# A change to a kernel

A Trainium2 kernel in raw Bass. Each change is traced through the code before it is run; then its result is given, and at the end why.

## The inputs

From the reference program:

~~~python
kernel_name = 'mk_adj_resnorm_d2_adj_r2_87d675'
~~~

The reference program's inputs, by name, type and shape:

~~~text
x: float32 [8, 1024, 128]
adj: int32 [1024, 1024]
L0_gnn_Wq: float32 [128, 128]
L0_gnn_bq: float32 [128]
L0_gnn_Wk: float32 [128, 128]
L0_gnn_bk: float32 [128]
L0_gnn_Wv: float32 [128, 128]
L0_gnn_bv: float32 [128]
L0_gnn_Wo: float32 [128, 128]
L0_gnn_bo: float32 [128]
L0_gnn_gamma: float32 [128]
L0_gnn_beta: float32 [128]
L1_gnn_W: float32 [128, 128]
L1_gnn_a: float32 [256, 1]
~~~

## The kernel

This version passes the check below. Parts that the changes do not touch are left out, as marked.

~~~python
import math
from contextlib import ExitStack
import numpy as np
import concourse.bass as bass
from concourse import mybir
F32 = mybir.dt.float32
F32R = mybir.dt.float32r
BF16 = mybir.dt.bfloat16
U8 = mybir.dt.uint8
I32 = mybir.dt.int32
ALU = mybir.AluOpType
ACT = mybir.ActivationFunctionType
AX = mybir.AxisListType
P = 128
HEADS = 4
SCORE_CLIP = 10.0
NEG_SLOPE = 0.2
LN_EPS = 1e-5
NEG_BIG = -1e30
def build(nc, x, adj, Wq, bq, Wk, bk, Wv, bv, Wo, bo, gamma, beta, W1, a1, out):
    B, N, F = x.shape
    assert F == P and N % P == 0
    NT = N // P
    DH = F // HEADS
    HALF = 512
    NH = N // HALF
    Q = 4
    NQ = N // Q
    assert NT * Q == DH and NT == 8
    SCALE = 1.0 / math.sqrt(DH)
    LO = float(np.exp(np.float32(-SCORE_CLIP)))
    HI = float(np.exp(np.float32(SCORE_CLIP)))
# ... lines 33 to 39 stand in the diff
        def sem(name):
            return ctx.enter_context(nc.semaphore(name))
        ident = sb("ident", [P, P])
# ... lines 43 to 49 stand in the diff
        bias_col = sb("bias_col", [P, 2])
        rows = sb("rows", [P, 4, F])
        a_sb = sb("a_sb", [P, 2])
        wa = sb("wa", [P, 2])
        eps_col = sb("eps_col", [P, 1])
        clip_t = sb("clip_t", [P, NT, N])
        keep_t = sb("keep_t", [P, NT, N], U8)
        bias_n = sb("bias_n", [P, NT, N], BF16)
        x_sb = sb("x_sb", [P, NT, F])
        xT = sb("xT", [P, N])
        k_st = sb("k_st", [P, HEADS, N], F32R)
        q_st = sb("q_st", [P, HEADS, N], F32R)
        v_sb = sb("v_sb", [P, NT, F])
# ... lines 63 to 71 stand in the diff
        mean = sb("mean", [P, NT])
        f_var = sb("f_var", [P, NT])
        ln_var = sb("ln_var", [P, NT])
        rstd_col = sb("rstd_col", [P, NT])
        sd_col = sb("sd_col", [P, NT, 2])
        row_max = sb("row_max", [P, NT])
        m_col = sb("m_col", [P, NT])
        u_cols = sb("u_cols", [P, 2, NT])
        d_slope = sb("d_slope", [P, NT])
        m_tmp = sb("m_tmp", [P, NT])
        den = sb("den", [P, NT])
        q_hi = u_sb[:, 0, :].bitcast(F32R)
        q_lo = u_sb[:, 1, :].bitcast(F32R)
        k_hi = u_sb[:, 2, :].bitcast(F32R)
        k_lo = u_sb[:, 3, :].bitcast(F32R)
# ... lines 87 to 113 stand in the diff
        wT_ps = sem("wT_ps")
        wT_ready = sem("wT_ready")
        wa_ps = sem("wa_ps")
# ... lines 117 to 124 left out
        lo_ready = sem("lo_ready")
        v_ready = sem("v_ready")
        stacked = sem("stacked")
        scores_ready = sem("scores_ready")
        exp_ready = sem("exp_ready")
        probs_ready = sem("probs_ready")
        u_ready = sem("u_ready")
        u_saved = sem("u_saved")
        sums_done = sem("sums_done")
# ... lines 134 to 139 stand in the diff
        var_ready = sem("var_ready")
        rstd_ready = sem("rstd_ready")
        act_chain = sem("act_chain")
        dve_chain = sem("dve_chain")
        x1_ready = sem("x1_ready")
        x1T_ps = sem("x1T_ps")
        x1T_ready = sem("x1T_ready")
# ... lines 147 to 149 left out
        sd_ready = sem("sd_ready")
        wh_ready = sem("wh_ready")
        m_ready = sem("m_ready")
        mrow_ps = sem("mrow_ps")
        slope_ready = sem("slope_ready")
        shifted = sem("shifted")
        exp1_ready = sem("exp1_ready")
        probs1_ready = sem("probs1_ready")
        h_ps = sem("h_ps")
# ... lines 159 to 169 stand in the diff
            sp.dma_start(u_sb[:].bitcast(I32), adj.rearrange("(t p) c -> p t c", p=P)
                         ).then_inc(adj_loaded, 16)
            for n, w in enumerate((Wq, Wk, Wv, Wo, W1)):
                sp.dma_start(w_nat[:, n, :], w).then_inc(w_loaded, 16)
            for n, b in enumerate((bq, bk)):
# ... lines 175 to 192 left out
            def batch(i, last):
                if not last:
                    sp.wait_ge(xb_ready, i * 2 + 2)
                    sp.dma_start(x_sb[:], x[bass.ds(i + 1, 1)].rearrange("a (t p) f -> p (a t) f", p=P)
                                 ).then_inc(x_loaded, 16)
                    stack(i + 1)
                sp.wait_ge(out_ready, i + 1)
                sp.dma_start(out[bass.ds(i, 1)].rearrange("a (t p) f -> p (a t) f", p=P),
                             out_sb.rearrange("p (t f) -> p t f", f=F)).then_inc(out_stored, 16)
            stack(0)
            with sp.Fori(0, B - 1) as i:
                batch(i, False)
            batch(B - 1, True)
            sp.wait_ge(out_stored, 16 * B + 16)
        @block.gpsimd
# ... lines 208 to 214 stand in the diff
            pool.memset(eps_col[:], LN_EPS).then_inc(consts, 1)
            pool.wait_ge(memsets, 5)
            pool.memset(one_hot[:, DH - 1:DH], 1.0).then_inc(consts, 1)
# ... lines 218 to 224 stand in the diff
            for h in range(HEADS):
                pool.wait_ge(consts, 6 + h)
                pool.memset(quad_first[h * DH:h * DH + 1, :], 1.0).then_inc(consts, 1)
# ... lines 228 to 234 stand in the diff
                                       ).then_inc(xb_ready, 1)
            with pool.Fori(0, B) as i:
                batch(i)
# ... lines 238 to 252 stand in the diff
                act.activation(xT[:], ps[0][:], ACT.Copy).then_inc(xT_ready, 1)
            def high_parts(i):
                act.wait_ge(q_ps, i + 1)
# ... lines 256 to 289 stand in the diff
                def exp1(t):
                    act.wait_ge(shifted, i * NT + t + 1)
                    act.activation(e_sb[:, t % E_SLOTS, :], e_sb[:, t % E_SLOTS, :], ACT.Exp
                                   ).then_inc(exp1_ready, 1)
                for t in range(NT):
                    if t >= E_SLOTS:
                        act.wait_ge(probs1_ready, i * NT + t - E_SLOTS + 1)
                    act.activation(e_sb[:, t % E_SLOTS, :], ps[0][:], ACT.Identity,
                                   bias=d_slope[:, t:t + 1]).then_inc(slope_ready, 1)
# ... lines 299 to 315 stand in the diff
            pe.wait_ge(w_loaded, 12 * 16)
            for n in range(5):
                mm = pe.transpose(ps_u[:, n * F:(n + 1) * F], w_nat[:, n, :], ident[:])
            mm.then_inc(wT_ps, 1)
            for t in range(NT):
# ... lines 321 to 323 left out
                for m in range(2):
                    dst = ps[m][:].bitcast(BF16)
# ... lines 326 to 334 left out
            def queries_keys(i):
# ... lines 336 to 338 left out
                mm.then_inc(xT_ps, 1)
                pe.wait_ge(xT_ready, i + 1)
                for n, (dst, done) in enumerate(((ps[1], q_ps), (ps[0], k_ps))):
                    for half in range(NH):
                        s = slice(half * HALF, (half + 1) * HALF)
                        mm = pe.matmul(dst[:, s], w_t[:, n, :], xT[:, s], start=True, stop=True)
                    mm.then_inc(done, 1)
            def values(i):
                for t in range(NT):
# ... lines 348 to 381 stand in the diff
                            mm = pe.matmul(ps_sum[h * DH:(h + 1) * DH, 0:NQ],
                                           one_hot[:, DH - 1 - k:2 * DH - 1 - k],
# ... lines 384 to 431 stand in the diff
                    mm = pe.matmul(ps[1][:, t * P:(t + 1) * P], x1T[:, t * P:(t + 1) * P], w_nat[:, 4, :],
                                   start=True, stop=True)
# ... lines 434 to 478 stand in the diff
            dve.wait_ge(adj_loaded, 16)
            for t in range(NT):
                a_t = u_sb[:, t, :].bitcast(I32)
# ... lines 482 to 491 left out
                for m, dst, a, b, op1 in ((0, clip_t, HI, LO, ALU.max), (1, keep_t, 255.0, 0.0, ALU.add)):
                    dve.tensor_scalar(dst[:, :, q],
                                      ps[m][:].bitcast(BF16)[:, 0:N].rearrange("p (c q) -> p c q", q=P),
                                      a, b, ALU.mult, op1).then_inc(adj_used, 1)
            dve.wait_ge(wa_ps, 1)
            dve.tensor_copy(wa[:], ps_small[:, 0:2]).then_inc(wa_ready, 1)
            def low_parts(i):
                for n, (src, hi, lo) in enumerate(((ps[1], q_hi, q_lo), (ps[0], k_hi, k_lo))):
                    dve.wait_ge(hi_ready, i * 2 + n + 1)
                    dve.scalar_tensor_tensor(out=lo, in0=src[:], scalar=bias_col[:, n:n + 1],
                                             in1=hi.bitcast(F32), op0=ALU.add, op1=ALU.subtract
                                             ).then_inc(lo_ready, 1)
            def values(i):
# ... lines 505 to 598 stand in the diff
                def mask1(t):
                    dve.wait_ge(exp1_ready, i * NT + t + 1)
                    dve.tensor_tensor(p_sb[:, t, :], e_sb[:, t % E_SLOTS, :], keep_t[:, t, :], ALU.min
                                      ).then_inc(probs1_ready, 1)
                for t in range(NT):
                    dve.wait_ge(slope_ready, i * NT + t + 1)
                    dve.scalar_tensor_tensor(out=e_sb[:, t % E_SLOTS, :], in0=ps[1][:],
                                             scalar=sd_col[:, t, 1:2], in1=e_sb[:, t % E_SLOTS, :],
                                             op0=ALU.add, op1=ALU.max).then_inc(shifted, 1)
# ... lines 608 to 635 stand in the diff
    import numpy as _np
    import concourse.bacc as _bacc
# ... lines 638 to 641 left out
    for name in _INS:
        a = _np.ascontiguousarray(inputs[name])
        arrays[f"in_{name}"] = a
        args.append(nc.dram_tensor(f"in_{name}", a.shape, _mybir.dt.from_np(a.dtype),
                                   kind="ExternalInput").ap())
    shape = tuple(inputs["x"].shape)
    args.append(nc.dram_tensor("out_dram", shape, _mybir.dt.from_np(_np.dtype("float32")),
# ... lines 649 to 652 left out
~~~

## The check

Each version is built for the chip and then run in the instruction-level simulator with its race detector on. The run must end, and the outputs must be finite and agree with the reference within bounds. A version can fail by a data race, a semaphore race, a deadlock, NaN or inf, wrong values, a read of memory that it has not written, or a refusal by the build. The simulator fills memory that was never written with NaN and refuses most reads of bytes that still belong to an earlier tile.

## Change 1, to the kernel above

~~~diff
--- before.py
+++ after.py
@@ -33,7 +33,11 @@
     E_SLOTS = 3
     LAG = 2
     P_SLOTS = 2 * HEADS
+    SEL_ROWS = NT * Q * P // N
+    EARLY = 4
     STACKS = 8 * HEADS
+    GROUPS = ((0, 1), (2, 3), (4, 5), (6, 7))
+    last_of = {g[-1]: n for n, g in enumerate(GROUPS)}
     with ExitStack() as ctx:
         def sb(name, shape, dt=F32):
             return ctx.enter_context(nc.sbuf_tensor(name, shape, dt))
@@ -43,7 +47,7 @@
         ident_bf = sb("ident_bf", [P, P], BF16)
         ones32 = sb("ones32", [P, DH])
         one_hot = sb("one_hot", [P, 2 * DH - 1])
-        sel = sb("sel", [P, NT * Q, P], BF16)
+        sel = sb("sel", [P, NT * Q, P], F32R)
         quad_first = sb("quad_first", [P, 1])
         w_nat = sb("w_nat", [P, 5, F])
         w_t = sb("w_t", [P, 5, F])
@@ -63,9 +67,7 @@
         e_sb = sb("e_sb", [P, E_SLOTS, N])
         p_sb = sb("p_sb", [P, P_SLOTS, N])
         u_sb = sb("u_sb", [P, NT, N])
-        r_sb = sb("r_sb", [P, NQ])
-        r_rest = sb("r_rest", [P, 2, NQ])
-        r_part = sb("r_part", [P, 3, NQ], BF16)
+        r_part = sb("r_part", [P, 2, NQ], F32R)
         x1 = sb("x1", [P, NT, F])
         stats = sb("stats", [P, NT, 6])
         halves = sb("halves", [P, 4, NT])
@@ -87,27 +89,29 @@
         adj_bf = [p_sb[:, n, 0:N // 2].bitcast(BF16) for n in range(2)]
         x1T = u_sb[:, 4, :]
         wh = u_sb[:, 5, :]
-        ctxT = p_sb[:, 0, :]
+        r_sb = e_sb[:, 0, 0:NQ]
+        parts = [p_sb[:, n, :] for n in (0, 6, 7, 0)]
         y0 = p_sb[:, 1, :]
         xb = p_sb[:, 2, :]
         z0 = p_sb[:, 3, :]
         x_beta = p_sb[:, 4, :]
         g0 = p_sb[:, 5, :]
-        hT = e_sb[:, 0, :]
-        den_sb = e_sb[:, 1, :]
-        h1 = p_sb[:, 0, :]
-        h_neg = p_sb[:, 1, :]
-        h_exp = p_sb[:, 2, :]
-        z1 = p_sb[:, 3, :]
-        out_sb = u_sb[:, 5, :]
+        hT = u_sb[:, 4, :]
+        h_exp = u_sb[:, 5, :]
+        h1 = u_sb[:, 6, :]
+        den_sb = u_sb[:, 7, :]
+        z1 = u_sb[:, 7, :]
+        out_sb = u_sb[:, 7, :]
         ps = [ctx.enter_context(nc.psum_tensor(f"ps{n}", [P, N], F32)) for n in range(2)]
         ps_u = ctx.enter_context(nc.psum_tensor("ps_u", [P, N], F32))
-        ps_sum = ctx.enter_context(nc.psum_tensor("ps_sum", [P, HALF], F32))
-        ps_small = ctx.enter_context(nc.psum_tensor("ps_small", [P, HALF], F32))
+        ps_rest = ctx.enter_context(nc.psum_tensor("ps_rest", [P, N], F32))
+        ps_sum = ps_rest[:, 0:HALF]
+        ps_small = ps_rest[:, HALF:N]
         w_loaded = sem("w_loaded")
         adj_loaded = sem("adj_loaded")
         memsets = sem("memsets")
         consts = sem("consts")
+        sel_ready = sem("sel_ready")
         adj_cmp = sem("adj_cmp")
         adj_ps = sem("adj_ps")
         adj_used = sem("adj_used")
@@ -134,6 +138,7 @@
         r_split = sem("r_split")
         r_ps = sem("r_ps")
         u_scaled = sem("u_scaled")
+        projected = sem("projected")
         added = sem("added")
         o_ps = sem("o_ps")
         xb_ready = sem("xb_ready")
@@ -159,11 +164,20 @@
         hT_ready = sem("hT_ready")
         den_ready = sem("den_ready")
         hp_ps = sem("hp_ps")
-        neg_ready = sem("neg_ready")
+        den_inv = sem("den_inv")
+        h1_ready = sem("h1_ready")
         elu_exp = sem("elu_exp")
         out_ready = sem("out_ready")
         out_stored = sem("out_stored")
+        ADDS = sum(len(g) - 1 for g in GROUPS) + 1
         DVE_CHAIN = 24
+        ACT_CHAIN = 4
+        def adds_before(j):
+            return sum(1 for g in GROUPS for c in g[1:] if c < j)
+        TAIL_PE = {5: "turn"}
+        TAIL_ACT = {3: "save", 5: "divide", 7: "elu", 17: "rstd"}
+        TAIL_DVE = {3: "den", 4: "inverse", 7: "residual", 9: "elu", 11: "stats0", 13: "stats1",
+                    15: "variance", 19: "out0", 21: "out1"}
         block = ctx.enter_context(nc.Block())
         @block.sync
         def _(sp):
@@ -208,7 +222,7 @@
         def _(pool):
             pool.memset(ident[:], 0.0).then_inc(memsets, 1)
             pool.memset(ident_bf[:], 0.0).then_inc(memsets, 1)
-            pool.memset(sel[:], 0.0).then_inc(memsets, 1)
+            pool.memset(p_sb[:, 2:2 + SEL_ROWS, :], 0.0).then_inc(memsets, 1)
             pool.memset(quad_first[:], 0.0).then_inc(memsets, 1)
             pool.memset(one_hot[:], 0.0).then_inc(memsets, 1)
             pool.memset(ones32[:], 1.0).then_inc(consts, 1)
@@ -218,7 +232,7 @@
             for m in (ident, ident_bf):
                 pool.affine_select(out=m[:], in_=m[:], compare_op=ALU.not_equal, fill=1.0, base=0,
                                    pattern=[[-1, P]], channel_multiplier=1).then_inc(consts, 1)
-            sel_v = sel[:].rearrange("p k (h d) -> p k h d", h=HEADS)
+            sel_v = p_sb[:, 2:2 + SEL_ROWS, :].rearrange("p a (k h d) -> p (a k) h d", h=HEADS, d=DH)
             pool.affine_select(out=sel_v, in_=sel_v, compare_op=ALU.not_equal, fill=1.0, base=0,
                                pattern=[[-1, NT * Q], [-DH, HEADS], [0, DH]], channel_multiplier=1
                                ).then_inc(consts, 1)
@@ -228,7 +242,7 @@
             pool.wait_ge(w_loaded, 12 * 16)
             def batch(i):
                 pool.wait_ge(x_loaded, i * 16 + 16)
-                pool.wait_ge(sums_done, i * NT + NT)
+                pool.wait_ge(u_ready, (i + 1) * NT * NH)
                 for dst, row in ((xb, 1), (x_beta, 3)):
                     pool.tensor_tensor(dst.rearrange("p (t f) -> p t f", f=F), x_sb[:],
                                        rows[:, row:row + 1, :].broadcast_to([P, NT, F]), ALU.add
@@ -238,15 +252,19 @@
         @block.scalar
         def _(act):
             act.preload_act_table_set("natural_log_exp_and_others")
+            act.wait_ge(consts, 10)
+            act.activation(sel[:].rearrange("p k m -> p (k m)"),
+                           p_sb[:, 2:2 + SEL_ROWS, :].rearrange("p a c -> p (a c)"), ACT.Copy
+                           ).then_inc(sel_ready, 1)
             act.wait_ge(wT_ps, 1)
             act.activation(w_t[:, 0:4, :].rearrange("p a f -> p (a f)"), ps_u[:, 0:4 * F], ACT.Copy
                            ).then_inc(wT_ready, 1)
             act.activation(w_t[:, 4, :], ps_u[:, 4 * F:5 * F], ACT.Copy).then_inc(wT_ready, 1)
-            def rstd_of(i, k):
+            def rstd_of(i, k, step):
                 act.wait_ge(var_ready, i * 3 + k + 1)
                 act.activation(ln_var[:], f_var[:], ACT.Ln, bias=eps_col[:], scale=1.0 / F
                                ).then_inc(act_chain, 1)
-                act.wait_ge(act_chain, i * 3 + k + 1)
+                act.wait_ge(act_chain, i * ACT_CHAIN + step)
                 act.activation(rstd_col[:], ln_var[:], ACT.Exp, scale=-0.5).then_inc(rstd_ready, 1)
             def save_xT(i):
                 act.wait_ge(xT_ps, i + 1)
@@ -256,34 +274,47 @@
                 act.activation(q_hi, ps[1][:], ACT.Identity, bias=bias_col[:, 0:1]).then_inc(hi_ready, 1)
                 act.wait_ge(k_ps, i + 1)
                 act.activation(k_hi, ps[0][:], ACT.Identity, bias=bias_col[:, 1:2]).then_inc(hi_ready, 1)
-            def batch(i, last):
+            def first_layer(i, tail):
                 def save_u(j, half):
                     act.wait_ge(u_ready, i * NT * NH + j * NH + half + 1)
-                    if j == 0 and half == 0:
-                        act.wait_ge(stacked, i * STACKS * 16 + STACKS * 16)
-                        act.wait_ge(out_stored, i * 16 + 16)
+                    if half == 0:
+                        if j == 0:
+                            act.wait_ge(stacked, i * STACKS * 16 + STACKS * 16)
+                        elif j == 5 and tail:
+                            act.wait_ge(out_ready, i)
+                        elif j == NT - 1:
+                            act.wait_ge(out_stored, i * 16 + 16)
                     act.activation(u_sb[:, j, half * HALF:(half + 1) * HALF],
                                    ps_u[:, half * HALF:(half + 1) * HALF], ACT.Copy).then_inc(u_saved, 1)
+                for g in range(NT * HEADS):
+                    act.wait_ge(scores_ready, i * NT * HEADS + g + 1)
+                    if g >= E_SLOTS:
+                        act.wait_ge(probs_ready, i * NT * HEADS + g - E_SLOTS + 1)
+                    elif tail:
+                        act.wait_ge(probs1_ready, i * NT - (NT - 1 - g) % E_SLOTS)
+                    act.activation(e_sb[:, g % E_SLOTS, :], ps[g % 2][:], ACT.Exp, scale=SCALE
+                                   ).then_inc(exp_ready, 1)
+                    if tail and g in TAIL_ACT:
+                        second_end(i - 1, TAIL_ACT[g])
+                    j, half = divmod(g - 2 * HEADS - LAG + 1, HEADS)
+                    if j >= 0 and half < NH:
+                        save_u(j, half)
+                saved = max(0, NT * HEADS - 2 * HEADS - LAG + 1)
                 for j in range(NT):
-                    for h in range(HEADS):
-                        g = j * HEADS + h
-                        act.wait_ge(scores_ready, i * NT * HEADS + g + 1)
-                        if g >= E_SLOTS:
-                            act.wait_ge(probs_ready, i * NT * HEADS + g - E_SLOTS + 1)
-                        act.activation(e_sb[:, g % E_SLOTS, :], ps[g % 2][:], ACT.Exp, scale=SCALE
-                                       ).then_inc(exp_ready, 1)
-                        if j and h >= 2:
-                            save_u(j - 1, h - 2)
-                save_u(NT - 1, 0)
-                save_u(NT - 1, 1)
+                    for half in range(NH):
+                        if j * HEADS + half >= saved:
+                            save_u(j, half)
+            def layers(i, last):
                 if not last:
                     save_xT(i + 1)
-                rstd_of(i, 0)
+                rstd_of(i, 0, 1)
                 if not last:
                     high_parts(i + 1)
-                rstd_of(i, 1)
-                act.wait_ge(x1T_ps, i + 1)
-                act.activation(x1T, ps_u[:], ACT.Copy).then_inc(x1T_ready, 1)
+                rstd_of(i, 1, 2)
+                for half in range(NH):
+                    s = slice(half * HALF, (half + 1) * HALF)
+                    act.wait_ge(x1T_ps, i * 2 + half + 1)
+                    act.activation(x1T[:, s], ps_u[:, s], ACT.Copy).then_inc(x1T_ready, 1)
                 act.wait_ge(wh_ps, i + 1)
                 act.activation(wh, ps[1][:], ACT.Copy).then_inc(wh_ready, 1)
                 act.wait_ge(mrow_ps, i * 2 + 1)
@@ -299,17 +330,33 @@
                     if t:
                         exp1(t - 1)
                 exp1(NT - 1)
-                act.wait_ge(h_ps, i + 1)
-                act.wait_ge(probs1_ready, i * NT + NT)
-                act.activation(hT, ps_u[:], ACT.Copy).then_inc(hT_ready, 1)
-                act.wait_ge(neg_ready, i + 1)
-                act.activation(h_exp, h_neg, ACT.Exp).then_inc(elu_exp, 1)
-                rstd_of(i, 2)
+            def second_end(i, step):
+                if step == "save":
+                    act.wait_ge(h_ps, i * 2 + 2)
+                    act.activation(hT, ps_u[:], ACT.Copy).then_inc(hT_ready, 1)
+                elif step == "divide":
+                    act.wait_ge(hp_ps, i + 1)
+                    act.wait_ge(den_inv, i + 1)
+                    for t in range(NT):
+                        ins = act.activation(h1[:, t * P:(t + 1) * P], ps_u[:, t * P:(t + 1) * P],
+                                             ACT.Identity, scale=den[:, t:t + 1])
+                    ins.then_inc(h1_ready, 1)
+                elif step == "elu":
+                    act.wait_ge(h1_ready, i + 1)
+                    act.activation(h_exp, h1, ACT.Relu, scale=-1.0).then_inc(act_chain, 1)
+                    act.wait_ge(act_chain, i * ACT_CHAIN + 3)
+                    act.activation(h_exp, h_exp, ACT.Exp, scale=-1.0).then_inc(elu_exp, 1)
+                elif step == "rstd":
+                    rstd_of(i, 2, 4)
             save_xT(0)
             high_parts(0)
+            first_layer(0, False)
             with act.Fori(0, B - 1) as i:
-                batch(i, False)
-            batch(B - 1, True)
+                layers(i, False)
+                first_layer(i + 1, True)
+            layers(B - 1, True)
+            for step in TAIL_ACT.values():
+                second_end(B - 1, step)
         @block.tensor
         def _(pe):
             pe.wait_ge(consts, 10)
@@ -348,34 +395,42 @@
                     mm = pe.matmul(ps_u[:, t * P:(t + 1) * P], xT[:, t * P:(t + 1) * P], w_t[:, 2, :],
                                    start=True, stop=True)
                 mm.then_inc(v_ps, 1)
-            def batch(i, last):
-                def scores(j, h):
-                    g = j * HEADS + h
-                    if g < 2:
+            def scores(i, j, h, tail):
+                g = j * HEADS + h
+                if g == 0:
+                    if tail:
+                        pe.wait_ge(slope_ready, i * NT)
+                    else:
                         pe.wait_ge(lo_ready, i * 2 + 2)
-                        pe.wait_ge(stacked, i * STACKS * 16 + STACKS * 16)
-                    else:
-                        pe.wait_ge(exp_ready, i * NT * HEADS + g - 1)
-                    for half in range(NH):
-                        s = slice(half * HALF, (half + 1) * HALF)
-                        mm = pe.matmul(ps[g % 2][:, s], k_st[:, h, j * P:(j + 1) * P], q_st[:, h, s],
-                                       start=True, stop=True)
-                    mm.then_inc(scores_ready, 1)
+                    pe.wait_ge(stacked, i * STACKS * 16 + STACKS * 16)
+                elif g == 1:
+                    if tail:
+                        pe.wait_ge(shifted, i * NT)
+                else:
+                    pe.wait_ge(exp_ready, i * NT * HEADS + g - 1)
+                for half in range(NH):
+                    s = slice(half * HALF, (half + 1) * HALF)
+                    mm = pe.matmul(ps[g % 2][:, s], k_st[:, h, j * P:(j + 1) * P], q_st[:, h, s],
+                                   start=True, stop=True)
+                mm.then_inc(scores_ready, 1)
+            def first_layer(i, tail):
                 def probs(j, h):
                     return p_sb[:, (j * HEADS + h) % P_SLOTS, :]
                 def times_v(j, half):
-                    if half == 0:
-                        pe.wait_ge(probs_ready, i * NT * HEADS + (j + 1) * HEADS)
                     if j:
                         pe.wait_ge(u_saved, i * NT * NH + (j - 1) * NH + half + 1)
-                    else:
+                    elif half == 0:
                         pe.wait_ge(v_ready, i + 1)
+                        if tail:
+                            pe.wait_ge(h1_ready, i)
                     s = slice(half * HALF, (half + 1) * HALF)
                     for h in range(HEADS):
                         d = slice(h * DH, (h + 1) * DH)
                         mm = pe.matmul(ps_u[d, s], v_sb[:, j, d], probs(j, h)[:, s], start=True, stop=True)
                     mm.then_inc(u_ready, 1)
                 def sums(j, quarters):
+                    if quarters[0] == 0:
+                        pe.wait_ge(probs_ready, i * NT * HEADS + (j + 1) * HEADS)
                     for c in quarters:
                         k = j * Q + c
                         for h in range(HEADS):
@@ -384,48 +439,67 @@
                                            probs(j, h)[:, c * NQ:(c + 1) * NQ],
                                            start=(k == 0), stop=(k == NT * Q - 1),
                                            skip_group_check=True)
-                    if c == Q - 1:
+                    if k == NT * Q - 1:
                         mm.then_inc(sums_done, 1)
-                for g in range(NT * HEADS + HEADS + LAG):
+                for g in range(EARLY if tail else 0, NT * HEADS + HEADS + LAG):
                     if g < NT * HEADS:
-                        scores(g // HEADS, g % HEADS)
+                        scores(i, g // HEADS, g % HEADS, tail)
+                    if tail and g in TAIL_PE:
+                        second_end(i - 1)
                     j, piece = divmod(g - HEADS - LAG, HEADS)
                     if j >= 0 and piece < 2:
-                        times_v(j, piece)
+                        sums(j, (2 * piece, 2 * piece + 1))
                     elif j >= 0:
-                        sums(j, (2 * piece - 4, 2 * piece - 3))
+                        times_v(j, piece - 2)
+            def layers(i, last):
+                def project(n, half):
+                    j = GROUPS[n][-1]
+                    final = n == len(GROUPS) - 1
+                    if half == 0 and n == 0:
+                        pe.wait_ge(u_saved, (i + 1) * NT * NH)
+                    if half == 0 or final:
+                        pe.wait_ge(added, i * ADDS + adds_before(j + 1) + (half if final else 0))
+                    for t in range(half * NT // 2, (half + 1) * NT // 2):
+                        mm = pe.matmul(ps_u[:, t * P:(t + 1) * P], parts[n][:, t * P:(t + 1) * P],
+                                       w_t[:, 3, :], start=(n == 0), stop=final, skip_group_check=True)
+                    if n == 0 and half == 1:
+                        mm.then_inc(projected, 1)
+                    if final:
+                        mm.then_inc(o_ps, 1)
                 pe.wait_ge(r_split, i + 1)
+                pe.wait_ge(sel_ready, 1)
                 pe.wait_ge(exp_ready, (i + 1) * NT * HEADS)
+                todo = []
                 for j in range(NT):
                     if j >= 2:
                         pe.wait_ge(u_scaled, i * NT + j - 1)
                     for c in range(Q):
-                        for n in range(3):
+                        for n in range(2):
                             mm = pe.matmul(ps[j % 2][:, c * NQ:(c + 1) * NQ], sel[:, j * Q + c, :],
-                                           r_part[:, n, :], start=(n == 0), stop=(n == 2))
+                                           r_part[:, n, :], start=(n == 0), stop=(n == 1))
                     mm.then_inc(r_ps, 1)
-                pe.wait_ge(added, (i + 1) * (NT - 1))
-                pe.wait_ge(u_saved, (i + 1) * NT * NH)
-                for t in range(NT):
-                    mm = pe.matmul(ps_u[:, t * P:(t + 1) * P], ctxT[:, t * P:(t + 1) * P], w_t[:, 3, :],
-                                   start=True, stop=True)
-                mm.then_inc(o_ps, 1)
+                    for n, half in ((n, half) for n in range(len(GROUPS) - 1) for half in range(2)):
+                        if j == min(GROUPS[n][-1] + 2 + half, NT - 1):
+                            project(n, half)
+                project(len(GROUPS) - 1, 0)
+                project(len(GROUPS) - 1, 1)
                 if not last:
                     queries_keys(i + 1)
-                pe.wait_ge(x1_ready, i + 1)
-                for t in range(NT):
-                    mm = pe.transpose(ps_u[:, t * P:(t + 1) * P], x1[:, t, :], ident[:])
-                mm.then_inc(x1T_ps, 1)
-                pe.wait_ge(x1T_ready, i + 1)
-                if not last:
-                    pe.wait_ge(lo_ready, i * 2 + 4)
                 for half in range(NH):
+                    pe.wait_ge(x1_ready, i * 2 + half + 1)
+                    for t in range(half * NT // 2, (half + 1) * NT // 2):
+                        mm = pe.transpose(ps_u[:, t * P:(t + 1) * P], x1[:, t, :], ident[:])
+                    mm.then_inc(x1T_ps, 1)
+                for half in range(NH):
+                    pe.wait_ge(x1T_ready, i * 2 + half + 1)
                     s = slice(half * HALF, (half + 1) * HALF)
-                    mm = pe.matmul(ps[0][:, s], wa[:, 1:2].broadcast_to([P, P]), x1T[:, s],
+                    mm = pe.matmul(ps_rest[:, s], wa[:, 1:2].broadcast_to([P, P]), x1T[:, s],
                                    start=True, stop=True)
                 mm.then_inc(drow_ps, 1)
-                for t in range(NT):
-                    mm = pe.matmul(ps_small[:, 2 * t:2 * t + 2], x1T[:, t * P:(t + 1) * P], wa[:],
+                if not last:
+                    pe.wait_ge(lo_ready, i * 2 + 4)
+                for t in range(NT):
+                    mm = pe.matmul(ps[0][:, 2 * t:2 * t + 2], x1T[:, t * P:(t + 1) * P], wa[:],
                                    start=True, stop=True)
                 mm.then_inc(sd_ps, 1)
                 for t in range(NT):
@@ -434,45 +508,57 @@
                 mm.then_inc(wh_ps, 1)
                 if not last:
                     values(i + 1)
-                pe.wait_ge(m_ready, i + 1)
                 pe.wait_ge(wh_ready, i + 1)
-                for n, dst in ((1, ps[0]), (0, ps[1])):
-                    for t in range(NT):
-                        mm = pe.matmul(dst[:, t * P:(t + 1) * P],
-                                       u_cols[:, n, t:t + 1].broadcast_to([P, P]),
-                                       ident[:], start=True, stop=True)
-                    mm.then_inc(mrow_ps, 1)
+                for half in range(NH):
+                    pe.wait_ge(m_ready, i * 2 + half + 1)
+                    for n, dst in ((1, ps[0]), (0, ps[1])):
+                        for t in range(half * NT // 2, (half + 1) * NT // 2):
+                            mm = pe.transpose(dst[:, t * P:(t + 1) * P],
+                                              u_cols[:, n, t:t + 1].broadcast_to([P, P]), ident[:])
+                        if half:
+                            mm.then_inc(mrow_ps, 1)
                 if not last:
                     pe.wait_ge(v_ready, i + 2)
-                for t in range(NT):
+                def sums1(group):
+                    for half in range(NH):
+                        s = slice(half * HALF, (half + 1) * HALF)
+                        for c in range(4):
+                            mm = pe.matmul((ps_sum, ps_small)[half][c * DH:(c + 1) * DH, :], ones32[:],
+                                           p_sb[:, 4 * group + c, s], start=(group == 0),
+                                           stop=(group == 1), skip_group_check=True)
+                    mm.then_inc(h_ps, 1)
+                for t in range(NT):
+                    if t == NT - 1 and not last:
+                        for g in range(2):
+                            scores(i + 1, 0, g, True)
                     pe.wait_ge(probs1_ready, i * NT + t + 1)
                     for half in range(NH):
                         s = slice(half * HALF, (half + 1) * HALF)
                         pe.matmul(ps_u[:, s], wh[:, t * P:(t + 1) * P], p_sb[:, t, s],
                                   start=(t == 0), stop=(t == NT - 1), skip_group_check=True)
-                    if t % 4 == 3:
-                        for half in range(NH):
-                            s = slice(half * HALF, (half + 1) * HALF)
-                            for c in range(4):
-                                mm = pe.matmul((ps_sum, ps_small)[half][c * DH:(c + 1) * DH, :], ones32[:],
-                                               p_sb[:, t - 3 + c, s], start=(t == 3),
-                                               stop=(t == NT - 1), skip_group_check=True)
-                mm.then_inc(h_ps, 1)
+                    if t == 3:
+                        sums1(0)
+                if not last:
+                    for g in range(2, EARLY):
+                        scores(i + 1, 0, g, True)
+                sums1(1)
+            def second_end(i):
+                pe.wait_ge(den_ready, i * 2 + 2)
+                for t in range(NT):
+                    pe.matmul(ps_small[:, t:t + 1], den_sb[:, t * P:(t + 1) * P], quad_first[:],
+                              start=True, stop=True)
                 pe.wait_ge(hT_ready, i + 1)
-                pe.wait_ge(den_ready, i * 2 + 2)
-                for t in range(NT):
-                    pe.matmul(ps[0][:, t:t + 1], den_sb[:, t * P:(t + 1) * P], quad_first[:],
-                              start=True, stop=True)
-                for t in range(NT):
-                    mm = pe.transpose(ps[1][:, t * P:(t + 1) * P], hT[:, t * P:(t + 1) * P], ident[:])
+                for t in range(NT):
+                    mm = pe.transpose(ps_u[:, t * P:(t + 1) * P], hT[:, t * P:(t + 1) * P], ident[:])
                 mm.then_inc(hp_ps, 1)
-                pe.wait_ge(neg_ready, i + 1)
             queries_keys(0)
             values(0)
-            pe.wait_ge(v_ready, 1)
+            first_layer(0, False)
             with pe.Fori(0, B - 1) as i:
-                batch(i, False)
-            batch(B - 1, True)
+                layers(i, False)
+                first_layer(i + 1, True)
+            layers(B - 1, True)
+            second_end(B - 1)
         @block.vector
         def _(dve):
             dve.wait_ge(consts, 10)
@@ -505,94 +591,138 @@
                 dve.wait_ge(v_ps, i + 1)
                 dve.tensor_tensor(v_sb[:], ps_u[:].rearrange("p (t f) -> p t f", f=F),
                                   rows[:, 0:1, :].broadcast_to([P, NT, F]), ALU.add).then_inc(v_ready, 1)
-            def batch(i, last):
+            def tiles(ap):
+                return ap.rearrange("p (t f) -> p t f", f=F)
+            HALF_TILES = (range(0, NT // 2), range(NT // 2, NT))
+            def first_layer(i, end):
+                for g in range(NT * HEADS):
+                    j = g // HEADS
+                    if g % HEADS == 0:
+                        if j >= 2:
+                            dve.wait_ge(u_ready, i * NT * NH + (j - 1) * NH)
+                        elif end:
+                            dve.wait_ge(h_ps, i * 2 - 1 + j)
+                    dve.wait_ge(exp_ready, i * NT * HEADS + g + 1)
+                    dve.scalar_tensor_tensor(out=p_sb[:, g % P_SLOTS, :], in0=e_sb[:, g % E_SLOTS, :],
+                                             scalar=LO, in1=clip_t[:, j, :], op0=ALU.max,
+                                             op1=ALU.min).then_inc(probs_ready, 1)
+                    if end and g in TAIL_DVE:
+                        end(TAIL_DVE[g])
+            def layers(i, last):
                 steps = [0]
-                def chain(ins):
+                def mark(ins):
                     steps[0] += 1
                     ins.then_inc(dve_chain, 1)
-                    dve.wait_ge(dve_chain, i * DVE_CHAIN + steps[0])
-                def tiles(ap):
-                    return ap.rearrange("p (t f) -> p t f", f=F)
-                def rstd(src, k):
-                    for t in range(NT):
+                    return steps[0]
+                def need(step):
+                    dve.wait_ge(dve_chain, i * DVE_CHAIN + step)
+                def chain(ins):
+                    need(mark(ins))
+                def take_stats(src, which):
+                    for t in which:
                         ins = dve.bn_stats(stats[:, t, :], src[:, t, :])
-                    chain(ins)
+                    return ins
+                def variance():
                     dve.tensor_tensor(halves[:, 0, :], stats[:, :, 1], stats[:, :, 4], ALU.add)
+                    step = mark(dve.tensor_tensor(halves[:, 1, :], stats[:, :, 1], stats[:, :, 4],
+                                                  ALU.subtract))
                     dve.tensor_tensor(halves[:, 2, :], stats[:, :, 2], stats[:, :, 5], ALU.add)
-                    chain(dve.tensor_tensor(halves[:, 1, :], stats[:, :, 1], stats[:, :, 4], ALU.subtract))
+                    need(step)
+                    step = mark(dve.tensor_tensor(halves[:, 3, :], halves[:, 1, :], halves[:, 1, :],
+                                                  ALU.mult))
                     dve.tensor_scalar(mean[:], halves[:, 0, :], 0.5, None, ALU.mult)
-                    chain(dve.tensor_tensor(halves[:, 3, :], halves[:, 1, :], halves[:, 1, :], ALU.mult))
+                    need(step)
                     dve.scalar_tensor_tensor(out=f_var[:], in0=halves[:, 3, :], scalar=F / 4,
                                              in1=halves[:, 2, :], op0=ALU.mult, op1=ALU.add
                                              ).then_inc(var_ready, 1)
-                def normalise(src, dst, k):
-                    dve.wait_ge(rstd_ready, i * 3 + k + 1)
-                    for t in range(NT):
+                def normalise(src, dst, which):
+                    for t in which:
                         ins = dve.tensor_scalar(dst[:, t, :], src[:, t, :], mean[:, t:t + 1],
                                                 rstd_col[:, t:t + 1], ALU.subtract, ALU.mult)
                     return ins
+                dve.wait_ge(sums_done, i + 1)
+                chain(dve.reciprocal(r_sb, ps_sum[:, 0:NQ]))
+                chain(dve.tensor_copy(r_part[:, 0, :], r_sb))
+                dve.tensor_tensor(r_part[:, 1, :], r_sb, r_part[:, 0, :].bitcast(F32), ALU.subtract
+                                  ).then_inc(r_split, 1)
+                dve.wait_ge(u_saved, (i + 1) * NT * NH)
+                starts = {g[0]: n for n, g in enumerate(GROUPS)}
+                group_of = {j: n for n, g in enumerate(GROUPS) for j in g}
+                def add(j):
+                    n = group_of[j]
+                    dve.wait_ge(u_scaled, i * NT + j + 1)
+                    if j - 1 not in starts:
+                        dve.wait_ge(added, i * ADDS + adds_before(j))
+                    for s in (slice(0, N),) if j < NT - 1 else (slice(0, HALF), slice(HALF, N)):
+                        dve.tensor_tensor(parts[n][:, s], parts[n][:, s], u_sb[:, j, s], ALU.add
+                                          ).then_inc(added, 1)
                 for j in range(NT):
-                    if j >= 2:
-                        dve.wait_ge(sums_done, i * NT + j - 1)
-                    for h in range(HEADS):
-                        g = j * HEADS + h
-                        dve.wait_ge(exp_ready, i * NT * HEADS + g + 1)
-                        dve.scalar_tensor_tensor(out=p_sb[:, g % P_SLOTS, :], in0=e_sb[:, g % E_SLOTS, :],
-                                                 scalar=LO, in1=clip_t[:, j, :], op0=ALU.max,
-                                                 op1=ALU.min).then_inc(probs_ready, 1)
-                dve.wait_ge(sums_done, i * NT + NT)
-                chain(dve.reciprocal(r_sb[:], ps_sum[:, 0:NQ]))
-                chain(dve.tensor_copy(r_part[:, 0, :], r_sb[:]))
-                chain(dve.tensor_tensor(r_rest[:, 0, :], r_sb[:], r_part[:, 0, :], ALU.subtract))
-                chain(dve.tensor_copy(r_part[:, 1, :], r_rest[:, 0, :]))
-                chain(dve.tensor_tensor(r_rest[:, 1, :], r_rest[:, 0, :], r_part[:, 1, :], ALU.subtract))
-                dve.tensor_copy(r_part[:, 2, :], r_rest[:, 1, :]).then_inc(r_split, 1)
-                dve.wait_ge(u_saved, (i + 1) * NT * NH)
-                for j in range(NT + 1):
-                    if j < NT:
-                        dve.wait_ge(r_ps, i * NT + j + 1)
-                        dst = ctxT if j == 0 else u_sb[:, j, :]
-                        dve.tensor_tensor(dst, u_sb[:, j, :], ps[j % 2][:], ALU.mult).then_inc(u_scaled, 1)
-                    if j >= 2:
-                        dve.wait_ge(u_scaled, i * NT + j)
-                        if j > 2:
-                            dve.wait_ge(added, i * (NT - 1) + j - 2)
-                        dve.tensor_tensor(ctxT, ctxT, u_sb[:, j - 1, :], ALU.add).then_inc(added, 1)
-                dve.wait_ge(o_ps, i + 1)
+                    if j in starts and starts[j] == len(GROUPS) - 1:
+                        dve.wait_ge(projected, i + 1)
+                    dve.wait_ge(r_ps, i * NT + j + 1)
+                    dst = parts[starts[j]] if j in starts else u_sb[:, j, :]
+                    dve.tensor_tensor(dst, u_sb[:, j, :], ps[j % 2][:], ALU.mult).then_inc(u_scaled, 1)
+                    if j and j - 1 not in starts:
+                        add(j - 1)
+                add(NT - 1)
                 dve.wait_ge(xb_ready, i * 2 + 2)
-                chain(dve.tensor_tensor(y0, ps_u[:], xb, ALU.add))
-                rstd(tiles(y0), 0)
+                for half in range(NH):
+                    s = slice(half * HALF, (half + 1) * HALF)
+                    dve.wait_ge(o_ps, i * 2 + half + 1)
+                    step = mark(dve.tensor_tensor(y0[:, s], ps_u[:, s], xb[:, s], ALU.add))
+                    if half:
+                        take_stats(tiles(y0), HALF_TILES[0])
+                    else:
+                        first = step
+                        need(first)
+                need(step)
+                chain(take_stats(tiles(y0), HALF_TILES[1]))
+                variance()
                 for t in range(NT):
                     ins = dve.scalar_tensor_tensor(out=tiles(g0)[:, t, :], in0=tiles(y0)[:, t, :],
                                                    scalar=mean[:, t:t + 1], in1=rows[:, 2, :],
                                                    op0=ALU.subtract, op1=ALU.mult)
                 chain(ins)
                 dve.wait_ge(rstd_ready, i * 3 + 1)
-                for t in range(NT):
-                    ins = dve.scalar_tensor_tensor(out=tiles(z0)[:, t, :], in0=tiles(g0)[:, t, :],
-                                                   scalar=rstd_col[:, t:t + 1], in1=tiles(x_beta)[:, t, :],
-                                                   op0=ALU.mult, op1=ALU.add)
-                chain(ins)
-                rstd(tiles(z0), 1)
-                normalise(tiles(z0), x1, 1).then_inc(x1_ready, 1)
+                done = []
+                for which in HALF_TILES:
+                    for t in which:
+                        ins = dve.scalar_tensor_tensor(out=tiles(z0)[:, t, :], in0=tiles(g0)[:, t, :],
+                                                       scalar=rstd_col[:, t:t + 1],
+                                                       in1=tiles(x_beta)[:, t, :],
+                                                       op0=ALU.mult, op1=ALU.add)
+                    done.append(mark(ins))
+                need(done[0])
+                take_stats(tiles(z0), HALF_TILES[0])
+                need(done[1])
+                chain(take_stats(tiles(z0), HALF_TILES[1]))
+                variance()
+                dve.wait_ge(rstd_ready, i * 3 + 2)
+                for which in HALF_TILES:
+                    normalise(tiles(z0), x1, which).then_inc(x1_ready, 1)
                 if not last:
                     low_parts(i + 1)
                 dve.wait_ge(drow_ps, i + 1)
                 dve.wait_ge(sd_ps, i + 1)
-                dve.tensor_copy(sd_col[:].rearrange("p t c -> p (t c)"), ps_small[:, 0:2 * NT]
+                dve.tensor_copy(sd_col[:].rearrange("p t c -> p (t c)"), ps[0][:, 0:2 * NT]
                                 ).then_inc(sd_ready, 1)
-                for t in range(NT):
-                    ins = dve.tensor_tensor_reduce(p_sb[:, t, :], ps[0][:], bias_n[:, t, :], 1.0, NEG_BIG,
-                                                   ALU.add, ALU.max, row_max[:, t:t + 1])
-                chain(ins)
-                dve.wait_ge(sd_ready, i + 1)
-                chain(dve.tensor_tensor(m_tmp[:], row_max[:], sd_col[:, :, 0], ALU.add))
-                dve.tensor_scalar(d_slope[:], sd_col[:, :, 1], NEG_SLOPE, None, ALU.mult)
-                chain(dve.scalar_tensor_tensor(out=m_col[:], in0=m_tmp[:], scalar=NEG_SLOPE, in1=m_tmp[:],
-                                               op0=ALU.mult, op1=ALU.max))
-                dve.tensor_tensor(u_cols[:, 0, :], sd_col[:, :, 0], m_col[:], ALU.subtract)
-                dve.scalar_tensor_tensor(out=u_cols[:, 1, :], in0=sd_col[:, :, 0], scalar=NEG_SLOPE,
-                                         in1=m_col[:], op0=ALU.mult, op1=ALU.subtract).then_inc(m_ready, 1)
+                for half, which in enumerate(HALF_TILES):
+                    w = slice(which[0], which[-1] + 1)
+                    for t in which:
+                        ins = dve.tensor_tensor_reduce(p_sb[:, t, :], ps_rest[:], bias_n[:, t, :], 1.0,
+                                                       NEG_BIG, ALU.add, ALU.max, row_max[:, t:t + 1])
+                    chain(ins)
+                    if half == 0:
+                        dve.wait_ge(sd_ready, i + 1)
+                    step = mark(dve.tensor_tensor(m_tmp[:, w], row_max[:, w], sd_col[:, w, 0], ALU.add))
+                    dve.tensor_scalar(d_slope[:, w], sd_col[:, w, 1], NEG_SLOPE, None, ALU.mult)
+                    need(step)
+                    chain(dve.scalar_tensor_tensor(out=m_col[:, w], in0=m_tmp[:, w], scalar=NEG_SLOPE,
+                                                   in1=m_tmp[:, w], op0=ALU.mult, op1=ALU.max))
+                    dve.tensor_tensor(u_cols[:, 0, w], sd_col[:, w, 0], m_col[:, w], ALU.subtract)
+                    dve.scalar_tensor_tensor(out=u_cols[:, 1, w], in0=sd_col[:, w, 0], scalar=NEG_SLOPE,
+                                             in1=m_col[:, w], op0=ALU.mult, op1=ALU.subtract
+                                             ).then_inc(m_ready, 1)
                 if not last:
                     values(i + 1)
                 dve.wait_ge(mrow_ps, i * 2 + 2)
@@ -608,28 +738,48 @@
                     if t:
                         mask1(t - 1)
                 mask1(NT - 1)
-                dve.wait_ge(h_ps, i + 1)
-                dve.tensor_copy(den_sb[:, 0:HALF], ps_sum[:]).then_inc(den_ready, 1)
-                dve.tensor_copy(den_sb[:, HALF:N], ps_small[:]).then_inc(den_ready, 1)
-                dve.wait_ge(hp_ps, i + 1)
-                chain(dve.reciprocal(den[:], ps[0][:, 0:NT]))
-                chain(dve.tensor_tensor(tiles(h1), tiles(ps[1][:]),
-                                        den[:].unsqueeze(2).broadcast_to([P, NT, F]), ALU.mult))
-                dve.tensor_scalar(h_neg, h1, 0.0, None, ALU.min).then_inc(neg_ready, 1)
-                chain(dve.scalar_tensor_tensor(out=tiles(z1), in0=tiles(h1), scalar=0.0, in1=x1[:],
-                                               op0=ALU.max, op1=ALU.add))
-                dve.wait_ge(elu_exp, i + 1)
-                chain(dve.scalar_tensor_tensor(out=h1, in0=h_exp, scalar=-1.0, in1=z1,
-                                               op0=ALU.add, op1=ALU.add))
-                rstd(tiles(h1), 2)
-                normalise(tiles(h1), tiles(out_sb), 2).then_inc(out_ready, 1)
-                dve.wait_ge(out_ready, i + 1)
-                assert steps[0] == DVE_CHAIN, steps
+                left = {}
+                def end(step):
+                    if step == "den":
+                        dve.wait_ge(h_ps, i * 2 + 2)
+                        dve.tensor_copy(den_sb[:, 0:HALF], ps_sum).then_inc(den_ready, 1)
+                        dve.tensor_copy(den_sb[:, HALF:N], ps_small).then_inc(den_ready, 1)
+                    elif step == "inverse":
+                        dve.wait_ge(hp_ps, i + 1)
+                        dve.reciprocal(den[:], ps_small[:, 0:NT]).then_inc(den_inv, 1)
+                    elif step == "residual":
+                        dve.wait_ge(h1_ready, i + 1)
+                        left["z1"] = mark(dve.scalar_tensor_tensor(
+                            out=tiles(z1), in0=tiles(h1), scalar=0.0, in1=x1[:], op0=ALU.max,
+                            op1=ALU.add))
+                    elif step == "elu":
+                        need(left["z1"])
+                        dve.wait_ge(elu_exp, i + 1)
+                        left["h1"] = mark(dve.scalar_tensor_tensor(
+                            out=h1, in0=h_exp, scalar=-1.0, in1=z1, op0=ALU.add, op1=ALU.add))
+                    elif step == "stats0":
+                        need(left["h1"])
+                        take_stats(tiles(h1), HALF_TILES[0])
+                    elif step == "stats1":
+                        left["stats"] = mark(take_stats(tiles(h1), HALF_TILES[1]))
+                    elif step == "variance":
+                        need(left["stats"])
+                        variance()
+                    elif step == "out0":
+                        dve.wait_ge(rstd_ready, i * 3 + 3)
+                        normalise(tiles(h1), tiles(out_sb), HALF_TILES[0])
+                    elif step == "out1":
+                        normalise(tiles(h1), tiles(out_sb), HALF_TILES[1]).then_inc(out_ready, 1)
+                        assert steps[0] == DVE_CHAIN, steps
+                return end
             low_parts(0)
             values(0)
+            first_layer(0, None)
             with dve.Fori(0, B - 1) as i:
-                batch(i, False)
-            batch(B - 1, True)
+                first_layer(i + 1, layers(i, False))
+            end = layers(B - 1, True)
+            for step in TAIL_DVE.values():
+                end(step)
 _INS = ["x", "adj", "L0_gnn_Wq", "L0_gnn_bq", "L0_gnn_Wk", "L0_gnn_bk", "L0_gnn_Wv", "L0_gnn_bv",
         "L0_gnn_Wo", "L0_gnn_bo", "L0_gnn_gamma", "L0_gnn_beta", "L1_gnn_W", "L1_gnn_a"]
 def kernel(**inputs):
~~~

### Trace

1. Hunks in order.
- Constants: SEL_ROWS = 8·4·128/1024 = 4, EARLY, GROUPS.
- SBUF: `sel` becomes F32R, `r_sb`/`r_rest` go, `r_part` is [P,2,NQ] F32R.
- Aliases: `r_sb` in e_sb 0, `parts` in p_sb 0, 6, 7, 0; hT, h_exp, h1, den_sb/z1/out_sb in u_sb 4 to 7. `ps_rest` joins ps_sum and ps_small.
- New semaphores sel_ready, projected, den_inv, h1_ready; ADDS, DVE_CHAIN = 24, ACT_CHAIN = 4, tail tables.
- Pool builds `sel` in p_sb 2..5 and its batch wait becomes u_ready.
- ACT, PE and DVE split into first_layer, layers and a second-layer end that overlaps the next batch. PE projects in four accumulated groups.

2. Space. sel 16384, p_sb, u_sb and clip_t 32768 each, bias_n, k_st and q_st 16384 each, e_sb 12288, keep_t 8192, x_sb, xT, v_sb and x1 4096 each, w_nat and w_t 2560 each, rows and r_part 2048 each, constants 1180, small columns about 740. The sum is about 211840 bytes against about 212,800 (about 208 KiB): about 1,000 spare, and padding of the few small tensors stays below that. PSUM: four tensors of 4 KiB, 16 KiB exactly. It fits.

3. sel. The view "p a (k h d) -> p (a k) h d" has flat index (a·8+k)·128+h·32+d, the old order. consts still reaches 10. ACT copies after `act.wait_ge(consts, 10)`, before its first Exp, and PE waits `sel_ready`. DVE writes p_sb 2 only after exp_ready 3, behind that copy in ACT's FIFO. adj_bf uses p_sb 0 and 1 only. Closed.

4. p_sb reuse. Does u_ready replace sums_done? PE now issues sums(j) at pieces 0,1 and times_v(j) at 2,3, so u_ready (j-1)·2 covers both readers of tile j-2. In the tail with i'=1, j=0 waits h_ps 1 (sums1(0), tiles 0..3, after the ps_u matmuls of t=0..3), j=1 waits h_ps 2. Pool's u_ready (i+1)·16 covers p_sb 2 and 4. Holds.

5. e_sb in the tail: g=0 waits 8i'-1 (t=6, slot 0), g=1 8i' (t=7, slot 1), g=2 8i'-2 (t=5, slot 2). Correct slots and counts.

6. Scores across batches. g=0 writes ps[0] after slope_ready 8i', g=1 ps[1] after shifted 8i', g≥2 after exp_ready. PE's early g=0..3 and the later start at 4 together issue each once. Banks are released by their readers.

7. Tail progress. ACT saves hT after Exp 3; DVE copies den after g=3; PE second_end follows scores 5 (which need only Exps 0..3); DVE inverse at g=4 and ACT divide at g=5 wait hp_ps. PE times_v(0,0) at g=8 waits h1_ready; sums at g=6 writes ps_sum, already copied out. rstd at ACT 17 follows DVE variance at 15, out0 at 19 follows it. ACT save_u(5,0) at g=29 waits out_ready from DVE 21; u_sb 7 waits out_stored. saved = 23, so tiles 6 and 7 are saved after the loop, none twice. No cycle appears in the printed lines; those of `stack` are left out.

8. Projection waits. DVE's adds are 1, 2, 3, then two for j=7: ADDS = 5. project(0,·) runs at PE j=3,4, needs added 1; project(1,·) at 5,6 needs 2; project(2,·) at 7 needs 3; the last halves need 4 and 5. DVE waits `projected` before parts[0] is reused at j=6, and PE gives it at j=4. Order and counts are sound.

9. Projection accumulation. The matmul is `start=(n == 0), stop=final, skip_group_check=True` into `ps_u[:, t*P:(t+1)*P]`. A slice is 128 fp32 = 512 bytes, so t=0..3 share one 2 KiB bank and t=4..7 the next. Do four starts in one bank survive until n=1? The Trainium skill's PSUM page says a first matmul clears the written bits of the whole bank on the quadrants it writes, not the data. All 128 partitions are written, so all four quadrants. By hand at n=0, half 0: t=0 clears the bank and sets columns 0..127; t=1 clears again, t=0's bits included; t=2 and t=3 do the same. After t=3 only columns 384..511 have bits.

10. Following to n=1: t=0 has start=False and a clear bit, so its result overwrites group 0's partial sum; t=1 and t=2 likewise; t=3 adds. n=2 and n=3 then add everywhere. Tiles t=0,1,2 lose the contribution of tiles 0 and 1 through Wo, and by the same count so do t=4,5,6. The old code summed all eight in SBUF and projected once, so it met no such thing. Nothing between n=0 and n=1 restores the bits: only TensorE changes them, and the intervening matmuls write ps[0]/ps[1]. Two of eight normalised terms vanish for six of eight row tiles, before y0 and the norms. The numbers remain finite.

11. Other start groups: r_part chunks finish n=0,1 before the next chunk starts in that bank; sums and sums1 start once per quadrant; the layer-1 ps_u groups fill one bank each. These are sound.

12. DVE chains. Marks: 2 + 2 + 1 + 2 + 1 + 2 + 1 + 2 + 6 + 1 + 1 + 1 + 2 = 24, matching. In `variance`, mean is now written after the marked halves 3, and `need(step)` does not cover it. The g0 loop reads `mean[:, t:t + 1]` with only the f_var op between and no wait. The vector page's measurement says one intervening DVE op removes the stale read, yet no semaphore orders it, so a strict detector could name it a race. The other readers of mean sit behind rstd_ready, which follows var_ready.

13. Remaining: drow in ps_rest comes after reciprocal and inverse have read it; sd in ps[0] after lo_ready; ps[0] is overwritten by mrow only after m_ready, later than the sd copy. y0's half-0 read is in the other bank from half 1's matmuls. Closed.

14. Weighing. The lost partial sums of steps 9 and 10 occur on every schedule and every batch. The unwaited mean of step 12 is only possible, and would be reported as a data race if the detector objects. The forecast is finite but wrong outputs.

Verdict before the run: it gives wrong values (chance of passing: 8 in 100).

### Result

The version failed with a data race.

~~~text
RaceCondition: Single-core race (core 0)
READ(mean) without proper synchronization with prior op WRITE(mean) which is DVE instruction #107, but this READ is only synchronized with DVE instructions through #106.
Prior Instruction I-2471 : DVE TensorScalarPtr out=[dt.float32@mean_set:[[8, 128], [1, 8]]] in=[dt.float32@halves_set:[[32, 128], [1, 8]], 0.5] op0=AluOpType.mult reverse0=False op1=AluOpType.bypass reverse1=False apply_transpose=False is_tensor_scalar_addr=False is_scalar_tensor_tensor=False is_tensor_tensor_scan=False negate_second_output=False 
Current Instruction I-2476 : DVE TensorScalarPtr out=[dt.float32@p_sb_set+5120:[[8192, 128], [1, 128]]] in=[dt.float32@p_sb_set+1024:[[8192, 128], [1, 128]], dt.float32@mean_set:[[8, 128], [1, 1]], dt.float32@rows_set+256:[[512, 128], [1, 128]]] op0=AluOpType.subtract reverse0=False op1=AluOpType.mult reverse1=False apply_transpose=False is_tensor_scalar_addr=False is_scalar_tensor_tensor=True is_tensor_tensor_scan=False negate_second_output=False 
~~~

## Trying a fix

Step 12: the `mean` write, DVE #107, follows the marked `halves[:, 3, :]`, so `need(step)` proves #106 only when I-2476 reads it for `g0`. Marking `mean` instead covers both. Steps 9 and 10 name a hidden fault: repeated starts per bank; one zero product opens each.

~~~diff
--- before.py
+++ after.py
@@ -460,7 +460,11 @@
                     if half == 0 or final:
                         pe.wait_ge(added, i * ADDS + adds_before(j + 1) + (half if final else 0))
+                    if n == 0:
+                        s = slice(half * HALF, (half + 1) * HALF)
+                        pe.matmul(ps_u[:, s], one_hot[:, 0:1].broadcast_to([P, P]), parts[0][:, s],
+                                  start=True, stop=False, skip_group_check=True)
                     for t in range(half * NT // 2, (half + 1) * NT // 2):
                         mm = pe.matmul(ps_u[:, t * P:(t + 1) * P], parts[n][:, t * P:(t + 1) * P],
-                                       w_t[:, 3, :], start=(n == 0), stop=final, skip_group_check=True)
+                                       w_t[:, 3, :], start=False, stop=final, skip_group_check=True)
                     if n == 0 and half == 1:
                         mm.then_inc(projected, 1)
@@ -629,7 +633,6 @@
                     dve.tensor_tensor(halves[:, 2, :], stats[:, :, 2], stats[:, :, 5], ALU.add)
                     need(step)
-                    step = mark(dve.tensor_tensor(halves[:, 3, :], halves[:, 1, :], halves[:, 1, :],
-                                                  ALU.mult))
-                    dve.tensor_scalar(mean[:], halves[:, 0, :], 0.5, None, ALU.mult)
+                    dve.tensor_tensor(halves[:, 3, :], halves[:, 1, :], halves[:, 1, :], ALU.mult)
+                    step = mark(dve.tensor_scalar(mean[:], halves[:, 0, :], 0.5, None, ALU.mult))
                     need(step)
                     dve.scalar_tensor_tensor(out=f_var[:], in0=halves[:, 3, :], scalar=F / 4,
~~~

The wait before `f_var` now counts the `mean` write and everything DVE issued ahead of it, and the chain stays at 24. Column 0 of `one_hot` is zero, so the opening product writes zeros over 512 columns and sets their bits; all four groups then add. Its operand `parts[0]` is ready at `added` 1 and is released by the same `projected`. No space is added. A further race behind the first remains the main risk. Chance of passing: 73 in 100.

The patched version passed the check.

The detector reported no race and the outputs agree within the bounds; the run was not on a chip. Marking `mean` cures the fault, with no more waits and the count still 24. The projection hunk was not run alone, so neither its need nor the lost sums are proven here. It costs two extra products a batch; by the PSUM page, setting `start` only on the first slice of each bank at `n == 0` would do without them.

## Why change 1 failed

A DVE read needs a semaphore wait that reaches the DVE write, or an explicit drain between the two, and a wait on a mark covers only what was issued up to it. The old kernel wrote `mean` before the chained product, so the wait covered both.

On a chip it is unclear: the Trainium skill's VectorE page measured one intervening DVE operation removing the stale read, an observation and not an ordering guarantee.

The trace in hindsight. Step 12 found the exact lines, then let a chip measurement about one intervening operation soften a question about the checker: "a strict detector could name it a race". The check runs with a race detector, and the code's repeated `chain` and `need` between DVE operations showed that such order was being supplied by semaphore.

Step 14 ranked this as "only possible". The wait is missing on every schedule, and the detector stops at the access, before outputs are compared; so the race comes before wrong values.

Steps 9 and 10 describe a second fault, which by the PSUM page loses partial sums on the chip. The patched version opens each bank once and then only adds, so it cannot meet it. The wrong values forecast for the failing version were not seen in any run, since the race ended it first.

To carry over. When a change moves a write past the instruction that carries the semaphore mark, check that a wait ahead of each later reader, on the same engine or another, still reaches the write. A missing wait is a race for the detector, even where an intervening operation was measured to hide it on the chip.
